# Reordering of stores, fetches and spills on the sync engine's queue in the second half of the feed-forward up projection

A Trainium2 kernel in raw Bass, reviewed for correctness before it was run.

## The reference

~~~python
import numpy as np
import jax
import jax.numpy as jnp
def _softmax(x, axis=-1):
    return jax.nn.softmax(x, axis=axis)
def _gelu(x):
    return jax.nn.gelu(x, approximate=True)
def _silu(x):
    return jax.nn.silu(x)
def _sigmoid(x):
    return jax.nn.sigmoid(x)
def _layernorm(x, axis=-1, eps=1e-05):
    m = jnp.mean(x, axis=axis, keepdims=True)
    v = jnp.var(x, axis=axis, keepdims=True)
    return (x - m) / jnp.sqrt(v + eps)
def _scatter_add(tgt, idx, src, axis=0):
    return tgt.at[idx].add(src)
def _segment_sum(src, seg, n):
    return jax.ops.segment_sum(src, seg, n)
kernel_name = 'mk_xattn_ffn_d1_seqx_r2_a51e40'
def setup_inputs(seed: int=0):
    np.random.seed(seed)
    _w = jnp.asarray
    def _rec_inputs():
        import jax
        import jax.numpy as jnp
        _rk = jax.random.key(seed)
        x = 7.22e-05 + 1 * jax.random.normal(jax.random.fold_in(_rk, 1), (16, 256, 512), jnp.float32)
        _lenS = 256 - jax.random.randint(jax.random.fold_in(_rk, 7), (16,), 0, max(1, 256 // 4) + 1, jnp.int32)
        _lenS2 = 256 - jax.random.randint(jax.random.fold_in(_rk, 8), (16,), 0, max(1, 256 // 4) + 1, jnp.int32)
        _ctx_1024P = jax.random.normal(jax.random.fold_in(_rk, 11), (16, 16, 512), jnp.float32)
        _ctx_1024c = jax.random.dirichlet(jax.random.fold_in(_rk, 511), 0.3 * jnp.ones((16,), jnp.float32), (16, 256))
        _ctx_1024t = jnp.einsum('bsk,bkd->bsd', _ctx_1024c, _ctx_1024P)
        _ctx_1024t = _ctx_1024t * jax.lax.rsqrt(jnp.mean(jnp.square(_ctx_1024t)) + 1e-12) * 0.953939
        ctx_1024 = 4.13588e-05 + 0.999923 * (_ctx_1024t + 0.3 * jax.random.normal(jax.random.fold_in(_rk, 611), (16, 256, 512), jnp.float32))
        return (x, ctx_1024)
    x, ctx_1024 = _rec_inputs()
    def _L0_xattn_setup():
        import jax, jax.numpy as jnp
        import numpy as np
        import math
        B, S, D, H = (4, 1024, 512, 16)
        HD = D // H
        def _rope_tables(seq_len, dim, base=10000.0):
            half = dim // 2
            inv_freq = 1.0 / base ** (jnp.arange(half, dtype=jnp.float32) / half)
            angles = jnp.arange(seq_len, dtype=jnp.float32)[:, None] * inv_freq[None, :]
            return (jnp.cos(angles), jnp.sin(angles))
        def _apply_rope(x, cos, sin):
            half = x.shape[-1] // 2
            x1, x2 = (x[..., :half], x[..., half:])
            c = cos[None, None, :, :]
            s = sin[None, None, :, :]
            return jnp.concatenate([x1 * c - x2 * s, x1 * s + x2 * c], axis=-1)
        key = jax.random.key(seed)
        ks = jax.random.split(key, 7)
        sc = 1.0 / math.sqrt(D)
        return {'Q': jax.random.normal(ks[0], (B, S, D), jnp.float32), 'K': jax.random.normal(ks[1], (B, S, D), jnp.float32), 'V': jax.random.normal(ks[2], (B, S, D), jnp.float32), 'Wq': jax.random.normal(ks[3], (D, D), jnp.float32) * sc, 'bq': jnp.zeros((D,), jnp.float32), 'Wk': jax.random.normal(ks[4], (D, D), jnp.float32) * sc, 'bk': jnp.zeros((D,), jnp.float32), 'Wv': jax.random.normal(ks[5], (D, D), jnp.float32) * sc, 'bv': jnp.zeros((D,), jnp.float32), 'Wo': jax.random.normal(ks[6], (D, D), jnp.float32) * sc, 'bo': jnp.zeros((D,), jnp.float32)}
    _L0_xattn_all = _L0_xattn_setup()
    _L0_xattn_in = {k: v for k, v in _L0_xattn_all.items() if k in ('Wq', 'bq', 'Wk', 'bk', 'Wv', 'bv', 'Wo', 'bo')}
    del _L0_xattn_all
    def _L0_ffn_setup():
        import jax, jax.numpy as jnp
        import numpy as np
        BLOCK = 32
        W_BITS = 4
        ACT_BITS = 16
        def act_qdq(x):
            qmax = 2.0 ** (ACT_BITS - 1) - 1.0
            scale = jnp.maximum(jnp.max(jnp.abs(x)) / qmax, 1e-12)
            return jnp.clip(jnp.round(x / scale), -qmax - 1.0, qmax) * scale
        def fixed_qdq_u16(x):
            scale = 1.0 / 65536.0
            return jnp.clip(jnp.round(x / scale), 0.0, 65535.0) * scale
        def lpbq_dequant(w):
            O, I = w.shape
            qmax = 2.0 ** (W_BITS - 1) - 1.0
            wb = w.reshape(O, I // BLOCK, BLOCK)
            s = jnp.maximum(jnp.max(jnp.abs(wb), axis=-1, keepdims=True) / qmax, 1e-12)
            wq = jnp.clip(jnp.round(wb / s), -qmax - 1.0, qmax) * s
            return wq.reshape(O, I)
        key = jax.random.key(seed)
        k1, k2, k3, k4 = jax.random.split(key, 4)
        B, S, H, I = (2, 2048, 512, 1536)
        x = jax.random.normal(k1, (B, S, H), jnp.float32)
        w_gate = jax.random.normal(k2, (I, H), jnp.float32) * 0.02
        w_up = jax.random.normal(k3, (I, H), jnp.float32) * 0.02
        w_down = jax.random.normal(k4, (H, I), jnp.float32) * 0.02
        return {'x': x, 'w_gate': w_gate, 'w_up': w_up, 'w_down': w_down}
    _L0_ffn_all = _L0_ffn_setup()
    _L0_ffn_in = {k: v for k, v in _L0_ffn_all.items() if k in ('w_gate', 'w_up', 'w_down')}
    del _L0_ffn_all
    return {'x': x, 'ctx_1024': ctx_1024, 'L0_xattn_Wq': _L0_xattn_in['Wq'], 'L0_xattn_bq': _L0_xattn_in['bq'], 'L0_xattn_Wk': _L0_xattn_in['Wk'], 'L0_xattn_bk': _L0_xattn_in['bk'], 'L0_xattn_Wv': _L0_xattn_in['Wv'], 'L0_xattn_bv': _L0_xattn_in['bv'], 'L0_xattn_Wo': _L0_xattn_in['Wo'], 'L0_xattn_bo': _L0_xattn_in['bo'], 'L0_ffn_w_gate': _L0_ffn_in['w_gate'], 'L0_ffn_w_up': _L0_ffn_in['w_up'], 'L0_ffn_w_down': _L0_ffn_in['w_down']}
def reference(x, ctx_1024, L0_xattn_Wq, L0_xattn_bq, L0_xattn_Wk, L0_xattn_bk, L0_xattn_Wv, L0_xattn_bv, L0_xattn_Wo, L0_xattn_bo, L0_ffn_w_gate, L0_ffn_w_up, L0_ffn_w_down):
    import jax
    import jax.numpy as jnp
    def _L0_xattn_ref(Q, K, V, Wq, bq, Wk, bk, Wv, bv, Wo, bo):
        import jax, jax.numpy as jnp
        import numpy as np
        import math
        B, S, D, H = (4, 1024, 512, 16)
        HD = D // H
        def _rope_tables(seq_len, dim, base=10000.0):
            half = dim // 2
            inv_freq = 1.0 / base ** (jnp.arange(half, dtype=jnp.float32) / half)
            angles = jnp.arange(seq_len, dtype=jnp.float32)[:, None] * inv_freq[None, :]
            return (jnp.cos(angles), jnp.sin(angles))
        def _apply_rope(x, cos, sin):
            half = x.shape[-1] // 2
            x1, x2 = (x[..., :half], x[..., half:])
            c = cos[None, None, :, :]
            s = sin[None, None, :, :]
            return jnp.concatenate([x1 * c - x2 * s, x1 * s + x2 * c], axis=-1)
        bs, n, _ = Q.shape
        q = (Q @ Wq.T + bq).reshape(bs, n, H, HD).transpose(0, 2, 1, 3)
        k = (K @ Wk.T + bk).reshape(bs, n, H, HD).transpose(0, 2, 1, 3)
        v = (V @ Wv.T + bv).reshape(bs, n, H, HD).transpose(0, 2, 1, 3)
        cos, sin = _rope_tables(n, HD)
        q = _apply_rope(q, cos, sin)
        k = _apply_rope(k, cos, sin)
        scores = jnp.einsum('bhqd,bhkd->bhqk', q, k) / math.sqrt(HD)
        causal = jnp.tril(jnp.ones((n, n), dtype=bool))
        scores = jnp.where(causal[None, None], scores, -jnp.inf)
        probs = jax.nn.softmax(scores, axis=-1)
        out = jnp.einsum('bhqk,bhkd->bhqd', probs, v)
        out = out.transpose(0, 2, 1, 3).reshape(bs, n, D)
        return out @ Wo.T + bo
    def _L0_ffn_ref(x, w_gate, w_up, w_down):
        import jax, jax.numpy as jnp
        import numpy as np
        BLOCK = 32
        W_BITS = 4
        ACT_BITS = 16
        def act_qdq(x):
            qmax = 2.0 ** (ACT_BITS - 1) - 1.0
            scale = jnp.maximum(jnp.max(jnp.abs(x)) / qmax, 1e-12)
            return jnp.clip(jnp.round(x / scale), -qmax - 1.0, qmax) * scale
        def fixed_qdq_u16(x):
            scale = 1.0 / 65536.0
            return jnp.clip(jnp.round(x / scale), 0.0, 65535.0) * scale
        def lpbq_dequant(w):
            O, I = w.shape
            qmax = 2.0 ** (W_BITS - 1) - 1.0
            wb = w.reshape(O, I // BLOCK, BLOCK)
            s = jnp.maximum(jnp.max(jnp.abs(wb), axis=-1, keepdims=True) / qmax, 1e-12)
            wq = jnp.clip(jnp.round(wb / s), -qmax - 1.0, qmax) * s
            return wq.reshape(O, I)
        x = act_qdq(x)
        up = act_qdq(x @ lpbq_dequant(w_up).T)
        gate = act_qdq(x @ lpbq_dequant(w_gate).T)
        sig = fixed_qdq_u16(jax.nn.sigmoid(gate))
        gate = act_qdq(gate * sig)
        o = act_qdq(gate * up)
        return o @ lpbq_dequant(w_down).T
    x = x + _L0_xattn_ref(_layernorm(x, axis=-1), ctx_1024, ctx_1024, L0_xattn_Wq, L0_xattn_bq, L0_xattn_Wk, L0_xattn_bk, L0_xattn_Wv, L0_xattn_bv, L0_xattn_Wo, L0_xattn_bo)
    x = x + _L0_ffn_ref(_layernorm(x, axis=-1), L0_ffn_w_gate, L0_ffn_w_up, L0_ffn_w_down)
    return x
_drawn_inputs = setup_inputs
def setup_inputs(seed=0):
    import zlib
    import numpy as np
    out = dict(_drawn_inputs(seed))
    spreads = {'L0_xattn_bq': (0.0, 0.433),
     'L0_xattn_bk': (0.0, 0.8),
     'L0_xattn_bv': (0.0, 0.1),
     'L0_xattn_bo': (0.0, 0.1)}
    factors = {}
    for name, (base, spread) in spreads.items():
        noise = np.random.default_rng([zlib.crc32(name.encode()), seed]).standard_normal(out[name].shape)
        drawn = base * np.exp(spread * noise) if base else spread * noise
        out[name] = jnp.asarray(drawn.astype(out[name].dtype))
    for name, factor in factors.items():
        out[name] = (out[name] * factor).astype(out[name].dtype)
    return out
~~~

## The kernel before

This version passed the check below.

Parts that the change does not touch are left out, as marked.

~~~python
from contextlib import ExitStack
import concourse.bass as bass
from concourse import mybir
ALU = mybir.AluOpType
ACT = mybir.ActivationFunctionType
AX = mybir.AxisListType
F32 = mybir.dt.float32
F16 = mybir.dt.float16
BF16 = mybir.dt.bfloat16
I32 = mybir.dt.int32
I16 = mybir.dt.int16
U16 = mybir.dt.uint16
REDUCE = bass.bass_isa.ReduceOp
P = 128
BATCH, SEQ, D = 16, 256, 512
HEADS, HD = 16, 32
INNER = 1536
DC = D // P
TT = SEQ // P
IC = INNER // P
HG = P // HD
GROUPS = HEADS // HG
QBLOCK = 32
LN_EPS = 1e-5
STEP_FLOOR = 1e-12
TINY = 1e-30
EXPONENT = 0x7F800000
SCORE_SCALE = float(HD) ** -0.5
MASKED = -1e30
WMAX = 7.0
QMAX = 32767.0
SIG = 65536.0
HALF_TURN = [(k + HD // 2) % HD for k in range(HD)]
MQ, MK, MV, MO = range(4)
MG, MU, MD = range(3)
RING = 4
GATE_LAG = 3
DOWN_SCAN, DOWN_SCANS = 9, 6
JOINS = ((0, 3), (3, 2)) + tuple((5 + n, 1) for n in range(9))
SUM_SCALE = 2.0 ** -17
HEADROOM = 2.0 ** 4
WHOLE, FIRST, REST = slice(0, D), slice(0, P), slice(P, D)
PARTS = ((MQ, FIRST), (MK, FIRST), (MQ, REST), (MK, REST), (MV, WHOLE), (MO, WHOLE))
# ... lines 44 to 50 left out
class Kilo:
    def __init__(self, tile):
        self.tile = tile
    def __call__(self, at, size, dt, pattern=None, **axes):
        part = self.tile[:, at * 512:(at + size) * 512]
        if dt is not I16:
            part = part.bitcast(dt)
        return part if pattern is None else part.rearrange(pattern, **axes)
PE_LINE = ("S0 PT3-1 V1 YT0-2 PV3-1 QK3 S1 PT0 QK0+1 PV0 YT1-2 S2 O0-1 PT1 QK1+1 XT0+2 O1-1 WT PV1 S3 PT2 XT1+2 "
           "QK2+1 V0+1 PV2")
ACT_LINE = ("xn2_0-2 Vev0 pte3-1 exps0 xn2_1-2 othi3-1 xn0+2 ytev0-2 Vev1 raw3 pte0 exps1 othi0 cthi0+2 cthi1+2 "
            "raw0+1 ytev1-2 exps2 pte1 xthi0+2 raw1+1 whi othi1 pte2 exps3 xthi1+2 xn1+3 raw2+1 othi2")
DVE_LINE = ("otlo2-1 max0 rope2 wqb recip0 wqc otlo3-1 ctlo1+1 peak-2 max1 rope3 bn0+3 recip1 bn1+3 otlo0 max2 "
            "x2_0-1 ctlo0+2 recip2 rope0+1 xtlo0+2 x2_1-1 wlo otlo1 max3 rope1+1 recip3 xtlo1+2 wqa+1")
POOL_LINE = "stat+2 stat2-2 norm3-1 norm0 wdeq res-1 norm1 norm2"
GATE_STEPS = ("wqa", "wqb", "wqc", "wdeq", "WT", "whi", "wlo")
# ... lines 67 to 97 left out
PE_BEGIN = ("MX0 XT0 XT1 QK0 QK1 S0 MX2 MX1 QK2 V1 S1 XT0+1 XT1+1 QK3 V0 QK0+1 PT0 S2 PV0 PT1 QK1+1 S3 PV1 XT0+2 "
            "XT1+2 MX3 PT2 QK2+1 V0+1 PV2")
ACT_BEGIN = ("sumw0 sumc sumw1 xn0 xn1 xthi0 hi0 cthi1 cthi0 xthi1 hi1 hi2 hi3 sumc+1 raw0 sumw2 sumw3 raw1 xn1+1 "
# ... lines 101 to 103 left out
DVE_BEGIN = ("bn0 bn1 scale0 xtlo0 lo0 ctlo1 ctlo0 xtlo1 lo1 bn1+1 lo2 lo3 bn0+1 rope0 max0 scale2 scale1 rope1 "
             "recip0 bn0+2 lo4 max1 xtlo1+1 xtlo0+1 bn1+2 ctlo1+1 ctlo0+1 rope2 recip1 rope3 max2 otlo0 rope0+1 "
             "lo5 recip2 max3 otlo1 xtlo0+2 xtlo1+2 scale3 bn0+3 bn1+3 recip3 rope1+1 ctlo0+2")
POOL_BEGIN = "stat stat+1 norm0 stat+2 norm1 norm2"
SUM_AT = (("pte", 0), ("pte", 1))
LATE_SETS = [(2 * k - 3, k) for k in range(2, BATCH // 2)]
PE_AFTER = {(i, "S", 3): [("MX", 2 + k, 0)] for i, k in LATE_SETS}
PE_AFTER[DOWN_SCAN + DOWN_SCANS, "S", 2] = [("MX", 10, 0)]
ACT_AFTER = {}
# ... lines 113 to 117 left out
DVE_AFTER = {(i, "max", 3): [("scale", 2 + k, 0)] for i, k in LATE_SETS}
DVE_AFTER[DOWN_SCAN + DOWN_SCANS, "max", 2] = [("scale", 10, 0)]
PE_PLAN = whole_plan(PE_BEGIN, PE_LINE, PE_AFTER)
ACT_PLAN = whole_plan(ACT_BEGIN, ACT_LINE, ACT_AFTER)
DVE_PLAN = whole_plan(DVE_BEGIN, DVE_LINE, DVE_AFTER)
POOL_PLAN = whole_plan(POOL_BEGIN, POOL_LINE, {})
PE_COUNT, ACT_COUNT, DVE_COUNT, POOL_COUNT = (counts_of(p) for p in (PE_PLAN, ACT_PLAN, DVE_PLAN, POOL_PLAN))
FILLS = {"QK": 1, "PT": 3, "PV": 1, "XT": 1, "V": 1, "O": 1, "YT": 1, "WT": 1, "MX": 1}
SUM_TURN = {}
# ... lines 127 to 137 left out
BANK = banks_of_fills()
def attend(nc, io, keep):
    with ExitStack() as ctx:
        def buf(name, shape, dt):
            return ctx.enter_context(nc.sbuf_tensor(name, shape, dt))
        def sem(name):
            return ctx.enter_context(nc.semaphore(name))
# ... lines 145 to 204 left out
        score_banks = ctx.enter_context(nc.psum_tensor("score_banks", [P, HG, D], F32))
        banks = ctx.enter_context(nc.psum_tensor("ring_banks", [P, RING, D], F32))
        ident = keep["ident"]
        Q_COL, K_COL, V_COL, O_COL, D_COL = 0, 1, 3, 4, 13
# ... lines 209 to 703 left out
N = 512
TOK = BATCH * SEQ
NG = TOK // N
W2 = 2 * N
PIECES = TOK // W2
NP = IC * PIECES
PAIRS = IC // 2
TG = N // P
# ... lines 712 to 719 left out
def quantum(dve, link, sc, what, unit=None):
    if unit is not None:
        link(dve.tensor_tensor(sc["top"], sc["top"], unit, ALU.mult))
    link(dve.tensor_scalar(sc[what + "_step"], sc["top"], 1.0 / QMAX, STEP_FLOOR, ALU.mult, ALU.max))
    link(dve.reciprocal(sc[what + "_per"], sc[what + "_step"]))
def chain_slots():
    first = [[] for _ in range(NP)]
    second = [[] for _ in range(NP)]
    T1, T2 = 28, 20
    for c in range(NP):
        first[c * T1 // NP].append(c)
        second[T1 + c * T2 // NP].append(c)
    return first, second
ND = NP // 2
U_RING = 9
FAR_PLACES = {0: 0, 1: 4, 2: 1, 3: 5, 4: 2, 5: 6, 8: 3}
NEAR_PLACES = {6: 0, 7: 1}
def unit_slot(u):
    return PIECES + u * 7 // 4
def feed_forward(nc, io, keep):
    with ExitStack() as ctx:
        def buf(name, shape, dt):
            return ctx.enter_context(nc.sbuf_tensor("ffn_" + name, shape, dt))
        def sem(name):
            return ctx.enter_context(nc.semaphore("ffn_" + name))
        sc = Scales(buf("scales", [P, len(Scales.names)], F32))
        peaks = buf("peaks", [P, 2 * NP], F32)
        rises = buf("rises", [P, NP], F32)
        act_peaks = buf("act_peaks", [P, NP + 1], F32)
        out_peaks = buf("out_peaks", [P, 2, NP], F32)
        crest = buf("crest", [P, 2], F32)
        crest_gate = buf("crest_gate", [P, 1], I16)
        crest_sig = buf("crest_sig", [P, 1], U16)
        run = buf("run", [P, 8], F32)
        block_max = buf("block_max", [P, D // QBLOCK], F32)
        step = buf("step", [P, 2, D // QBLOCK], F32)
        per_step = buf("per_step", [P, D // QBLOCK], F32)
        row_step = buf("row_step", [P, 1], F32)
        row_inv = buf("row_inv", [P, 1], F32)
        qg = keep["qg"]
        row_back = buf("row_back", [P, 2 * IC], F32)
        wide = Kilo(buf("wide", [P, 64 * 512], I16))
        rest = Kilo(buf("rest", [P, 24 * 512], I16))
        ring = Kilo(buf("ring", [P, 16 * 512], I16))
        u_steps = buf("u_steps", [P, 2, W2], I16)
        xq = wide(0, 64, F16, "p (s n c t) -> p s n c t", s=2, n=NG, c=DC)
        xt_in = keep["xt_all"]
        spread = rest(4, 1, F32)[:, 0:P]
        kept = qg[:, :].bitcast(F32).rearrange("p (k t) -> p k t", t=W2)
        steps_of_piece = qg[:, :].rearrange("p (s t) -> p s t", t=W2)
        w = rest(0, 4, F16, "p (b s c o) -> p b s c o", b=2, s=2, c=DC)
        stage = rest(4, 12, F32, "p (b t) -> p b t", b=3)
        sig_steps = rest(16, 8, U16, "p (b t) -> p b t", b=4)
        chain = ring(0, 16, F32, "p (b t) -> p b t", b=4)
        x_steps = ring(0, 8, I16, "p (b c t) -> p b c t", b=2, c=DC)
        w_raw = ring(8, 4, F32, "p (b t) -> p b t", b=2)
        w_deq = ring(12, 4, F32, "p (b t) -> p b t", b=2)
        w_q = rest(20, 1, I16)
        parts = rest(16, 4, F16, "p (b s c o) -> p b s c o", b=2, s=2, c=DC)
        far = wide(0, 56, F32, "p (b t) -> p b t", b=7)
        near = ring(0, 16, F32, "p (b t) -> p b t", b=2)
        u_more = wide(56, 8, I16, "p (b t) -> p b t", b=2)
        oq = wide(0, 48, F16, "p (g s m t) -> p g s m t", g=2, s=2, m=IC)
        y = wide(48, 8, F32, "p (t d) -> p t d", t=TG)
        o_steps = wide(56, 4, I16, "p (b a t) -> p b a t", b=2, a=2)
        w_down_units = rest(0, 24, F16, "p (u s c o) -> p u s c o", u=IC, s=2, c=DC)
        w_down = w_down_units.rearrange("p (r k) s c o -> p s k c r o", k=IC // DC)
        du_steps = u_steps[:, :, :].rearrange("p b (a t) -> p b a t", a=2)
        du = ring(0, 16, F32, "p (b a t) -> p b a t", b=4, a=2)
        banks = ctx.enter_context(nc.psum_tensor("ffn_banks", [P, 4, 2, N], F32))
        unread = banks[:, 0:2, :, :].rearrange("p b h n -> p (b h n)")
        down_banks = banks[:, :, :, :].rearrange("p (g a) h n -> p g (a h) n", g=2)
        x_scaled, x_rounded, xq_ready = sem("x_scaled"), sem("x_rounded"), sem("xq_ready")
        w_in = [sem(f"w_in{b}") for b in range(2)]
        filled, staged, peaked = sem("filled"), sem("staged"), sem("peaked")
        stored = [sem(f"stored{b}") for b in range(3)]
        raw_in = [sem(f"raw_in{b}") for b in range(2)]
        w_rounded, w_dequantised, w_turned = sem("w_rounded"), sem("w_dequantised"), sem("w_turned")
        w_hi, w_split = sem("w_hi"), sem("w_split")
        parts_stored = [sem(f"parts_stored{b}") for b in range(2)]
        joined, top_spread, top_ready = sem("joined"), sem("top_spread"), sem("top_ready")
        u_backed = sem("u_backed")
        g_scaled, a_scaled, u_scaled = sem("g_scaled"), sem("a_scaled"), sem("u_scaled")
        gate_in = [sem(f"gate_in{b}") for b in range(2)]
        crested, crest_step = sem("crested"), sem("crest_step")
        g_steps, sig_ready, act_peaked = sem("g_steps"), sem("sig_ready"), sem("act_peaked")
        sig_stored = [sem(f"sig_stored{b}") for b in range(2)]
        sig_back = [sem(f"sig_back{b}") for b in range(4)]
        sig2_ready, sig2_used, a_steps = sem("sig2_ready"), sem("sig2_used"), sem("a_steps")
        u_in = [sem(f"u_in{b}") for b in range(U_RING)]
        u_rounded, u_peaked, a_sized = sem("u_rounded"), sem("u_peaked"), sem("a_sized")
        a_out = [sem(f"a_out{b}") for b in range(4)]
        a_back = [[sem(f"a_back{q}_{j}") for j in range(2)] for q in range(PAIRS)]
        w_down_in = [sem(f"w_down_in{k}") for k in range(IC // DC)]
        du_in = [sem(f"du_in{b}") for b in range(4)]
        du_rounded, o_rounded, split = sem("du_rounded"), sem("o_rounded"), sem("split")
        summed_in = [sem(f"x2_loaded{t}") for t in range(TG)]
        down_filled, summed = sem("down_filled"), sem("summed")
        y_stored = [sem(f"y_stored{t}") for t in range(TG)]
        dve_step = sem("dve_step")
        block = ctx.enter_context(nc.Block())
        first, second = chain_slots()
        unit_at = [unit_slot(u) for u in range(2 * IC)]
        gate_pieces = io["gates"].rearrange("m p (j c) -> m j p c", c=W2)
        up_pieces = io["ups"].rearrange("m p (j c) -> m j p c", c=W2)
        up_doubles = io["ups"].rearrange("m p (j c) -> m j p c", c=2 * W2)
        up_pairs = io["ups"].rearrange("(q a) p (n c) -> n q p a c", a=2, c=N)
        x2_tiles = io["x2"].rearrange("b (t p) d -> (b t) p d", p=P)
        out_tiles = io["out"].rearrange("b (t p) d -> (b t) p d", p=P)
        def is_kept(s):
            return s < NP and s % 2 == 0
        stage_uses = [s for s in range(2 * NP) if not is_kept(s)]
        stage_turn = {s: k for k, s in enumerate(stage_uses)}
        def stage_of(s):
            return kept[:, s // 2, :] if is_kept(s) else stage[:, stage_turn[s] % 3, :]
        def pair_of(s):
            return s % 3 if s < NP else (s - NP + 3) % 4
        def was_stored(eng, s):
            k = stage_turn[s]
            eng.wait_ge(stored[k % 3], 16 * (k // 3 + 1))
        double_order = [ND - 1] + list(range(0, ND - 1, 2)) + list(range(1, ND - 1, 2))
        signs_doubles = io["signs"].rearrange("m p (j c) -> m j p c", c=2 * W2)
        signs_pairs = io["signs"].rearrange("(q a) p (j c) -> q j p a c", a=2, c=W2)
        a_pairs = qg[:, :].rearrange("p (q a j c) -> p q j a c", a=2, j=PIECES, c=W2)
        doubles = qg[:, :].rearrange("p (d t) -> p d t", t=2 * W2)
        size_slots = [[] for _ in range(NP + 1)]
        for c, t in [(c, t) for t in range(NP) for c in second[t]]:
            if c % 2:
                size_slots[min(t + 3, NP)].append(c // 2)
        def u_place(r):
            return near[:, NEAR_PLACES[r], :] if r in NEAR_PLACES else far[:, FAR_PLACES[r], :]
        def u_of(k):
            return u_steps[:, :, :].rearrange("p b t -> p (b t)") if k % 3 == 0 else u_more[:, k % 3 - 1, :]
        def sig_place(c):
            k = c // 2
            half = k // 2 % 2
            return chain[:, c % 4, half * N:(half + 1) * N].bitcast(U16)
        @block.sync
        def _(sp):
            def load_w(m):
                if m >= IC:
                    u = m - IC
                    sp.wait_ge(parts_stored[u % 2], 16 * (u // 2 + 1))
                if m >= 2:
                    sp.wait_ge(filled, PIECES * (m - 1))
                sp.dma_start(w[:, m % 2], io["w_parts"][m]).then_inc(w_in[m % 2], 16)
            def load_raw(u):
                if u >= 2:
                    sp.wait_ge(w_rounded, u - 1)
                sp.dma_start(w_raw[:, u % 2, :], io["ffn_w"][IC + u]).then_inc(raw_in[u % 2], 16)
            def store_piece(s):
                sp.wait_ge(staged, s + 1)
                k = stage_turn[s]
                dst = gate_pieces[s // PIECES, s % PIECES] if s < NP else up_pieces[(s - NP) // PIECES, s % PIECES]
                sp.dma_start(dst, stage[:, k % 3, :]).then_inc(stored[k % 3], 16)
            def load_gate(c):
                was_stored(sp, c)
                if c >= 4:
                    sp.wait_ge(act_peaked, c - 3)
                else:
                    sp.wait_ge(w_turned, 2 * IC)
                sp.dma_start(chain[:, c % 4, :], gate_pieces[c // PIECES, c % PIECES]).then_inc(gate_in[c % 4 // 2], 16)
            def spill(c):
                sp.wait_ge(act_peaked, c + 1)
                sp.dma_start(io["sigs"][c // 2], sig_steps[:, c % 4, :]).then_inc(sig_stored[c % 4 // 2], 16)
            def fetch(c):
                k = c // 2
                sp.wait_ge(sig_stored[k % 2], 16 * (k // 2 + 1))
                if k < 4:
                    sp.wait_ge(act_peaked, NP - 2 + 2 * (k % 2))
                else:
                    sp.wait_ge(a_steps, c - 7)
                sp.dma_start(sig_place(c), io["sigs"][k]).then_inc(sig_back[k % 4], 16)
            def load_again(k):
                r, d = (k - 1) % U_RING, double_order[k]
                for c in (2 * d, 2 * d + 1):
                    was_stored(sp, NP + c)
                if k > U_RING:
                    sp.wait_ge(u_rounded, k - U_RING + 1)
                else:
                    sp.wait_ge(a_steps, NP)
                sp.dma_start(u_place(r), up_doubles[d // 2, d % 2]).then_inc(u_in[r], 16)
            def store_signed(d):
                sp.wait_ge(a_steps, 2 * d + 2)
                sp.dma_start(signs_doubles[d // 2, d % 2], doubles[:, d, :]).then_inc(a_out[d % 4], 16)
            def load_signed(q, j):
                last = max(double_order.index(2 * m + j // 2) for m in (2 * q, 2 * q + 1))
                sp.wait_ge(u_peaked, last + 1)
                for d in (4 * q + j // 2, 4 * q + 2 + j // 2):
                    sp.wait_ge(a_out[d % 4], 16 * (d // 4 + 1))
                sp.dma_start(a_pairs[:, q, j], signs_pairs[q, j]).then_inc(a_back[q][j % 2], 16)
            for b in range(2):
                load_w(b)
            for u in range(2):
                load_raw(u)
            for s in range(NP):
                if s % PIECES == 0 and s > 0:
                    load_w(s // PIECES + 1)
                if not is_kept(s):
                    store_piece(s)
                for u in range(2 * IC):
                    if unit_at[u] + 1 == s and u + 2 < 2 * IC:
                        load_raw(u + 2)
                    if unit_at[u] + 3 == s:
                        sp.wait_ge(w_split, u + 1)
                        sp.dma_start(io["w_parts"][IC + u], parts[:, u % 2]).then_inc(parts_stored[u % 2], 16)
            for c in (1, 3):
                load_gate(c)
            for t in range(NP):
                s = NP + t
                if t % PIECES == 0 and s // PIECES + 1 < 2 * IC:
                    load_w(s // PIECES + 1)
                for c in first[t]:
                    if c % 2 and c >= 5:
                        load_gate(c)
                    if c % 2 and c >= 3:
                        spill(c - 2)
                for c in second[t]:
                    if c == 0:
                        spill(NP - 1)
                        for b in (1, 3, 5, 7):
                            fetch(b)
                    if c % 2 and c + 8 < NP:
                        fetch(c + 8)
                        store_signed(c // 2)
                store_piece(s)
            for d in range((NP - 8) // 2, ND):
                store_signed(d)
            for k in [7, 8] + list(range(10, 13)):
                load_again(k)
            for b in range(2):
                sp.wait_ge(parts_stored[b], 16 * IC)
            for b in range(3):
                last = [k for k in range(len(stage_uses)) if k % 3 == b][-1]
                sp.wait_ge(stored[b], 16 * (last // 3 + 1))
            sp.wait_ge(u_rounded, 1)
            for m in range(IC):
                k, r = divmod(m, DC)
                unit = r * (IC // DC) + k
                sp.dma_start(w_down_units[:, unit], io["w_parts"][2 * IC + unit]).then_inc(w_down_in[k], 16)
            for k in range(13, ND):
                load_again(k)
            for q in range(PAIRS):
                load_signed(q, 0)
            def load_u(g, q):
                r = g * PAIRS + q
                if r < 4:
                    sp.wait_ge(u_rounded, 17 + r // 2)
                else:
                    sp.wait_ge(du_rounded, r - 3)
                sp.dma_start(du[:, r % 4], up_pairs[g, q]).then_inc(du_in[r % 4], 16)
            def load_x2(g, t):
                if g > 0:
                    sp.wait_ge(y_stored[t], 16 * g)
                else:
                    sp.wait_ge(u_peaked, ND)
                sp.dma_start(y[:, t, :], x2_tiles[g * TG + t]).then_inc(summed_in[t], 16)
            def store_y(g, t):
                sp.wait_ge(summed, g * TG + t + 1)
                sp.dma_start(out_tiles[g * TG + t], y[:, t, :]).then_inc(y_stored[t], 16)
            for g in range(NG + 2):
                for q in range(PAIRS):
                    if g < NG:
                        load_u(g, q)
                    if g < 2 * (PIECES - 1) and g % 2 == 0:
                        load_signed(q, g // 2 + 1)
                    if g >= 2 and q == 0:
                        for t in range(TG):
                            load_x2(g - 2, t)
                    if g >= 2 and q >= 2:
                        store_y(g - 2, q - 2)
            for t in range(TG):
                sp.wait_ge(y_stored[t], 16 * NG)
        @block.tensor
        def _(pe):
            def turn_unit(u):
                pe.wait_ge(w_dequantised, u + 1)
                if u >= 2:
                    pe.wait_ge(w_split, u - 1)
                for c in range(DC):
                    last = pe.transpose(banks[:, 3, u % 2, c * P:(c + 1) * P], w_deq[:, u % 2, c * P:(c + 1) * P],
                                        keep["ident"][:, :])
                last.then_inc(w_turned, 1)
            def piece(s):
                m, j = divmod(s, PIECES)
                if j == 0:
                    pe.wait_ge(w_in[m % 2], 16 * (m // 2 + 1))
                if s < NP:
                    if s >= 3:
                        pe.wait_ge(staged, s - 2)
                elif s == NP:
                    pe.wait_ge(w_split, 2 * IC)
                elif s < NP + 4:
                    pe.wait_ge(staged, s - 3)
                else:
                    pe.wait_ge(staged, s - 3)
                for half in range(2):
                    n = 2 * j + half
                    if m == 0:
                        pe.wait_ge(xq_ready, n + 1)
                    k = 0
                    for c in range(DC):
                        for wp, xp in ((0, 0), (0, 1), (1, 0)):
                            last = pe.matmul(banks[:, pair_of(s), half, :], w[:, m % 2, wp, c, :], xq[:, xp, n, c, :],
                                             start=(k == 0), stop=(k == 3 * DC - 1))
                            k += 1
                last.then_inc(filled, 1)
            pe.wait_ge(joined, 1)
            pe.matmul(banks[:, 3, 0, 0:P], keep["ones"][:, :], spread, start=True, stop=True).then_inc(top_spread, 1)
            for s in range(NP):
                piece(s)
                for u in range(2 * IC):
                    if unit_at[u] + 2 == s:
                        turn_unit(u)
            for s in range(NP, 2 * NP):
                piece(s)
            def three(g, m, t, start, stop):
                wk, c = divmod(m, DC)
                for k, (op, wp) in enumerate(((0, 0), (1, 0), (0, 1))):
                    last = pe.matmul(down_banks[:, g % 2, t, :], oq[:, g % 2, op, m, t * P:(t + 1) * P],
                                     w_down[:, wp, wk, c], start=(start and k == 0), stop=(stop and k == 2))
                return last
            for g in range(NG - 1):
                if g < 2:
                    pe.wait_ge(staged, 2 * NP)
                else:
                    pe.wait_ge(summed, TG * (g - 1))
                for m in range(IC):
                    if m % 2 == 0:
                        pe.wait_ge(split, g * PAIRS + m // 2 + 1)
                    if g == 0 and m % DC == 0:
                        pe.wait_ge(w_down_in[m // DC], 16 * DC)
                    for t in range(TG):
                        last = three(g, m, t, m == 0, m == IC - 1)
                        if m == IC - 1:
                            last.then_inc(down_filled, 1)
            g = NG - 1
            pe.wait_ge(summed, TG * (g - 1))
            pe.wait_ge(split, NG * PAIRS)
            for t in range(TG):
                for m in range(IC):
                    last = three(g, m, t, m == 0, m == IC - 1)
                last.then_inc(down_filled, 1)
        @block.scalar
        def _(act):
            def round_x(n):
                if n >= 2:
                    act.wait_ge(xq_ready, n - 1)
                act.activation(x_steps[:, n % 2], xt_in[:, n], ACT.Copy, scale=sc["x_per"]).then_inc(x_rounded, 1)
            def evacuate(s):
                act.wait_ge(filled, s + 1)
                if not is_kept(s):
                    k = stage_turn[s]
                    if k >= 3:
                        act.wait_ge(peaked, stage_uses[k - 3] + 1)
                        act.wait_ge(stored[k % 3], 16 * (k // 3))
                act.activation(stage_of(s), banks[:, pair_of(s)].rearrange("p h n -> p (h n)"), ACT.Copy,
                               scale=row_back[:, s // PIECES:s // PIECES + 1]).then_inc(staged, 1)
            act.wait_ge(x_scaled, 1)
            round_x(0)
            round_x(1)
            for s in range(NP):
                if s + 1 < PIECES:
                    round_x(2 * s + 2)
                    round_x(2 * s + 3)
                evacuate(s)
                for u in range(2 * IC):
                    if unit_at[u] + 3 == s:
                        act.wait_ge(w_turned, u + 1)
                        if u >= 2:
                            act.wait_ge(parts_stored[u % 2], 16 * (u // 2))
                        act.activation(parts[:, u % 2, 0].rearrange("p c o -> p (c o)"), banks[:, 3, u % 2, :],
                                       ACT.Copy).then_inc(w_hi, 1)
            def sizes(d):
                act.wait_ge(a_out[d % 4], 16 * (d // 4 + 1))
                act.activation(doubles[:, d, :], doubles[:, d, :], ACT.Abs).then_inc(a_sized, 1)
            def load_early(k):
                r, d = (k - 1) % U_RING, double_order[k]
                for c in (2 * d, 2 * d + 1):
                    was_stored(act, NP + c)
                act.dma_start(u_place(r), up_doubles[d // 2, d % 2]).then_inc(u_in[r], 16)
            act.wait_ge(u_backed, 1)
            for t in range(NP):
                evacuate(NP + t)
                for k in range(1, U_RING + 1):
                    if k - 1 in FAR_PLACES and t == NP - PIECES + FAR_PLACES[k - 1] % 4:
                        load_early(k)
                for c in first[t]:
                    if c == 0:
                        act.wait_ge(g_scaled, 1)
                        act.activation(crest_gate[:, :], crest[:, 0:1], ACT.Copy, scale=sc["g_per"]).then_inc(crest_step, 1)
                        act.wait_ge(crest_step, 1)
                        act.activation(crest[:, 1:2], crest_gate[:, :], ACT.Sigmoid, scale=sc["g_step"]).then_inc(crested, 1)
                    if c % 2:
                        act.wait_ge(gate_in[c % 4 // 2], 16 * (c // 4 + 1))
                        src = chain[:, c % 4, :]
                    else:
                        act.wait_ge(peaked, c + 1)
                        src = kept[:, c // 2, :]
                    act.activation(steps_of_piece[:, c, :], src, ACT.Copy, scale=sc["g_per"]).then_inc(g_steps, 1)
                    act.wait_ge(g_steps, c + 1)
                    if c >= 4:
                        act.wait_ge(act_peaked, c - 3)
                    act.activation(chain[:, c % 4, :], steps_of_piece[:, c, :], ACT.Sigmoid,
                                   scale=sc["g_step"]).then_inc(sig_ready, 1)
                for c in second[t]:
                    if c % 2:
                        continue
                    if c < 4:
                        act.wait_ge(act_peaked, NP - 3 + c)
                    else:
                        act.wait_ge(sig2_used, c // 2 - 1)
                    act.activation(chain[:, c % 4, :], steps_of_piece[:, c, :], ACT.Sigmoid,
                                   scale=sc["g_step"]).then_inc(sig2_ready, 1)
                for d in size_slots[t]:
                    sizes(d)
            late = [d for d in size_slots[NP] if d != ND - 1]
            act.wait_ge(u_scaled, 1)
            for k in range(ND):
                if k == 0:
                    src = stage[:, 1:3, :].rearrange("p b t -> p (b t)")
                else:
                    r = (k - 1) % U_RING
                    act.wait_ge(u_in[r], 16 * ((k - 1) // U_RING + 1))
                    src = u_place(r)
                if k >= 3:
# ... lines 1146 to 1171 left out
        def _(dve):
# ... lines 1173 to 1241 left out
            for t in range(NP):
# ... lines 1243 to 1257 left out
                if NP - 1 in first[t]:
# ... lines 1259 to 1261 left out
                    link(dve.tensor_tensor(sc["a_fold"], sc["a_unit"], sc["a_per"], ALU.mult))
                for c in second[t]:
                    if c % 2:
                        dve.wait_ge(sig_back[c // 2 % 4], 16 * (c // 8 + 1))
# ... lines 1266 to 1320 left out
def build(nc, io):
    def scratch(name, shape, dt):
        return nc.dram_tensor(name + "_dram", shape, dt, kind="Internal").ap()
# ... lines 1324 to 1329 left out
    with ExitStack() as ctx:
        keep = {
            "qg": ctx.enter_context(nc.sbuf_tensor("qg", [P, NP * W2], I16)),
            "ident": ctx.enter_context(nc.sbuf_tensor("ident", [P, P], F32)),
            "x2_peaks": ctx.enter_context(nc.sbuf_tensor("x2_peaks", [P, BATCH], F32)),
            "ones": ctx.enter_context(nc.sbuf_tensor("ones", [P, P], F32)),
            "row_power": ctx.enter_context(nc.sbuf_tensor("row_power", [P, 2 * IC], F32)),
            "down_inv": ctx.enter_context(nc.sbuf_tensor("down_inv", [P, 1], F32)),
            "down_half": ctx.enter_context(nc.sbuf_tensor("down_half", [P, 1], F32)),
# ... lines 1339 to 1342 left out
def kernel(x, ctx_1024, L0_xattn_Wq, L0_xattn_bq, L0_xattn_Wk, L0_xattn_bk, L0_xattn_Wv, L0_xattn_bv,
# ... lines 1344 to 1354 left out
    arrays = {
# ... lines 1356 to 1364 left out
        "tables": np.stack([np.tile(np.concatenate(t), (heads, 1))[:, None, :] * scales
# ... lines 1366 to 1369 left out
    io = {k: nc.dram_tensor(f"in_{k}", v.shape, F32, kind="ExternalInput").ap() for k, v in arrays.items()}
    io["out"] = nc.dram_tensor("out_y", (BATCH, SEQ, D), F32, kind="ExternalOutput").ap()
# ... lines 1372 to 1375 left out
~~~

## The change

While the up projection runs, the sync engine stores each staged piece to DRAM and also feeds the second sigmoid pass: it spills and fetches sigmoid steps and stores signed activations. The change issues a slot's piece store ahead of that slot's second-pass traffic, most of whose commands wait on the vector engine's `a_steps`. The piece's store is then not held up by that slot's second-pass commands on the sync engine's queue. Slots with no second-pass work keep their order.

~~~diff
--- before.py
+++ after.py
@@ -933,17 +933,20 @@
                     if c % 2 and c >= 5:
                         load_gate(c)
                     if c % 2 and c >= 3:
                         spill(c - 2)
+                if second[t]:
+                    store_piece(s)
                 for c in second[t]:
                     if c == 0:
                         spill(NP - 1)
                         for b in (1, 3, 5, 7):
                             fetch(b)
                     if c % 2 and c + 8 < NP:
                         fetch(c + 8)
                         store_signed(c // 2)
-                store_piece(s)
+                if not second[t]:
+                    store_piece(s)
             for d in range((NP - 8) // 2, ND):
                 store_signed(d)
             for k in [7, 8] + list(range(10, 13)):
                 load_again(k)
~~~

## The check

The check is the build for the chip, then a run in the instruction-level simulator with its race detector on. The run must end, and the outputs must be finite and agree with the reference within bounds. The ways it can end:

A. it passes
B. a data race: two accesses to the same memory (SBUF, PSUM or DRAM) that nothing orders, a PSUM bank conflict among them
C. a semaphore race: a wait that different increments can meet, or an increment or clear that is not ordered with a wait and can change what the wait sees
D. deadlock or hang: instructions wait on each other for ever, whether the build finds the cycle, the simulator stops, or the run times out
E. NaN or inf turns up in an output or on the way
F. wrong values: finite, but they differ from the reference by more than the check allows
G. a read of memory that was never written or still holds another tile's data, or an access out of bounds
H. the build refuses the kernel: no space, an operand or instruction that the hardware rules do not allow, or a check of the builder such as low-precision accumulation
I. the chip stops the program with an error

## The review, before the run

Sizes: `IC`=12, `PIECES`=4, `NP`=48, `ND`=24. `chain_slots` fills `first[0..27]` and `second[28..47]`, so only slots 28 to 47 change. When `second[t]` is empty its loop does nothing, so the two guards amount to "store before the second loop". Each slot issues exactly one `store_piece(s)`, and the store order over s is unchanged.

**Deadlock: the first thing to fear, because SP now blocks on `staged` before it issues the fetches.**
- `store_piece(48+t)` needs `evacuate(48+t)`, the first work of ACT's slot t. That needs `filled` of piece s, and `peaked` and `stored` of piece s-3 from slot t-3, plus ACT's slot t-1.
- Slot 28: `second[28]`=[0,1,2]. The store waits for `staged`>=77. ACT's slot 27 handles only c=47. Its gate load was issued in SP slot 27, and `spill(47)` and `fetch(1)` are not among its needs. The store completes its wait, then the spill and the fetches of 1, 3, 5 and 7 follow.
- Slots 29 and 30: ACT c=4 waits for `sig2_used`>=1, which is DVE c=0 and needs no fetch. ACT c=6 waits for 2, which is DVE c=2 behind c=1 and `fetch(1)`, already issued in SP slot 28.
- Later slots: `fetch(c+8)` goes out in the slot of c, three or four slots before DVE needs it.
- `sizes(d)` in ACT slot t waits on `a_out` from `store_signed(d)`, issued in SP slot t-3. The store in SP slot t depends only on ACT slots up to t-1, hence on `store_signed` from slot t-4 or earlier. The last one inside the loop is d=19: SP slot 44, ACT slot 47. d=20 to 23 are in `size_slots[NP]`, after ACT's loop. No cycle.

**Staging buffers.** `evacuate` still waits for `peaked` and `16 * (k // 3)` on `stored[k % 3]`. Each store waits for its own `staged`, so one store per semaphore is in flight. The last turns are 69, 70 and 71, so the final waits are for 384 on each semaphore, as before. The u phase reads `stage[:, 1:3]`, turns 70 and 71, unchanged.

**Orderings the old position gave by accident.** A completed store used to imply that `a_steps` had passed that slot's odd c. Possible users of that implication:
- The chain halves: `fetch` waits for `a_steps >= c - 7` itself. ACT's even slots wait for `act_peaked` or `sig2_used`.
- `doubles[:, d]`: the store waits for `a_steps >= 2d+2`, and ACT's in-place Abs waits for `a_out`.
- `sigs` in DRAM: `fetch` waits for `sig_stored`.
- `far` over `xq`: the loads follow the evacuation of the last piece that reads each region. `near` over `chain` waits for `a_steps >= NP`.
- `ups` in DRAM: `load_early` and `load_again` use `was_stored`, and `load_u` follows SP's final waits on `stored`.
- Weights: `load_w` keeps its place and its `filled` wait.

None depends on the moved store.

**Least trusted: `a_out[d % 4]`.** `store_signed(0)` goes out in slot 28 and `store_signed(4)` (c=9) in slot 31, on the same semaphore. ACT's `sizes(0)` waits for 16 late in slot 31, and nothing makes `store_signed(4)` wait for that. The DMA page of the Trainium skill warns that two DMAs in flight on one semaphore can fill each other's count.

The old order had the same missing explicit edge and passed. It did place `store_piece(76)` behind `store_signed(0)`, so `stored`, waited on by `evacuate(79)`, gave an indirect hint of completion. That hint is now lost for pairs three slots apart. For pairs four slots apart the new order has an edge, because the store ahead waits for an evacuation that follows `sizes(d)`. Both stores are on one queue. Three slots hold 72 matmuls with 512 columns, about 15 µs at the skill's warm rate, against a few µs for a 512 KiB store. A report here is possible but unlikely.

`sig_back` and `sig_stored` keep their explicit guards. Shapes, dtypes, indices, numerics, initialisation and instruction legality are untouched.

Chances: A 86%, B 3%, C 6%, D 3%, E 0.3%, F 0.7%, G 0.5%, H 0.3%, I 0.2%.

Forecast: A

## The result

The version failed with a semaphore race.

~~~text
SemaphoreRace: SP (I-10749) increments semaphore 209:ffn_a_out0 from 16 to 32 and is not ordered after Activation (I-15666)'s wait for it >= 16, which can be met by SP (I-10723) (incremented it to 16) and also by this update: on hardware the wait may pass after either.
~~~

## The repair

A later version passed the same check. Against the failing version:

~~~diff
--- before.py
+++ after.py
@@ -802,19 +802,19 @@
         g_scaled, a_scaled, u_scaled = sem("g_scaled"), sem("a_scaled"), sem("u_scaled")
         gate_in = [sem(f"gate_in{b}") for b in range(2)]
         crested, crest_step = sem("crested"), sem("crest_step")
         g_steps, sig_ready, act_peaked = sem("g_steps"), sem("sig_ready"), sem("act_peaked")
         sig_stored = [sem(f"sig_stored{b}") for b in range(2)]
         sig_back = [sem(f"sig_back{b}") for b in range(4)]
         sig2_ready, sig2_used, a_steps = sem("sig2_ready"), sem("sig2_used"), sem("a_steps")
         u_in = [sem(f"u_in{b}") for b in range(U_RING)]
         u_rounded, u_peaked, a_sized = sem("u_rounded"), sem("u_peaked"), sem("a_sized")
-        a_out = [sem(f"a_out{b}") for b in range(4)]
+        a_out = [sem(f"a_out{b}") for b in range(8)]
         a_back = [[sem(f"a_back{q}_{j}") for j in range(2)] for q in range(PAIRS)]
         w_down_in = [sem(f"w_down_in{k}") for k in range(IC // DC)]
         du_in = [sem(f"du_in{b}") for b in range(4)]
         du_rounded, o_rounded, split = sem("du_rounded"), sem("o_rounded"), sem("split")
         summed_in = [sem(f"x2_loaded{t}") for t in range(TG)]
         down_filled, summed = sem("down_filled"), sem("summed")
         y_stored = [sem(f"y_stored{t}") for t in range(TG)]
         dve_step = sem("dve_step")
         block = ctx.enter_context(nc.Block())
@@ -895,24 +895,24 @@
                 for c in (2 * d, 2 * d + 1):
                     was_stored(sp, NP + c)
                 if k > U_RING:
                     sp.wait_ge(u_rounded, k - U_RING + 1)
                 else:
                     sp.wait_ge(a_steps, NP)
                 sp.dma_start(u_place(r), up_doubles[d // 2, d % 2]).then_inc(u_in[r], 16)
             def store_signed(d):
                 sp.wait_ge(a_steps, 2 * d + 2)
-                sp.dma_start(signs_doubles[d // 2, d % 2], doubles[:, d, :]).then_inc(a_out[d % 4], 16)
+                sp.dma_start(signs_doubles[d // 2, d % 2], doubles[:, d, :]).then_inc(a_out[d % 8], 16)
             def load_signed(q, j):
                 last = max(double_order.index(2 * m + j // 2) for m in (2 * q, 2 * q + 1))
                 sp.wait_ge(u_peaked, last + 1)
                 for d in (4 * q + j // 2, 4 * q + 2 + j // 2):
-                    sp.wait_ge(a_out[d % 4], 16 * (d // 4 + 1))
+                    sp.wait_ge(a_out[d % 8], 16 * (d // 8 + 1))
                 sp.dma_start(a_pairs[:, q, j], signs_pairs[q, j]).then_inc(a_back[q][j % 2], 16)
             for b in range(2):
                 load_w(b)
             for u in range(2):
                 load_raw(u)
             for s in range(NP):
                 if s % PIECES == 0 and s > 0:
                     load_w(s // PIECES + 1)
                 if not is_kept(s):
@@ -1088,19 +1088,19 @@
                 evacuate(s)
                 for u in range(2 * IC):
                     if unit_at[u] + 3 == s:
                         act.wait_ge(w_turned, u + 1)
                         if u >= 2:
                             act.wait_ge(parts_stored[u % 2], 16 * (u // 2))
                         act.activation(parts[:, u % 2, 0].rearrange("p c o -> p (c o)"), banks[:, 3, u % 2, :],
                                        ACT.Copy).then_inc(w_hi, 1)
             def sizes(d):
-                act.wait_ge(a_out[d % 4], 16 * (d // 4 + 1))
+                act.wait_ge(a_out[d % 8], 16 * (d // 8 + 1))
                 act.activation(doubles[:, d, :], doubles[:, d, :], ACT.Abs).then_inc(a_sized, 1)
             def load_early(k):
                 r, d = (k - 1) % U_RING, double_order[k]
                 for c in (2 * d, 2 * d + 1):
                     was_stored(act, NP + c)
                 act.dma_start(u_place(r), up_doubles[d // 2, d % 2]).then_inc(u_in[r], 16)
             act.wait_ge(u_backed, 1)
             for t in range(NP):
                 evacuate(NP + t)
~~~

## Which parts matter

Each of these was run through the same check:

- only the part of the repair at lines 904 to 904 (from `sp.dma_start(signs_doubles[d // 2, d % 2], doubles[:, d, :]).then_inc(`) of the failing version: was refused by the build ("IndexError: list index out of range /   line 1345, in build: feed_forward(nc, io, keep) /   line 857, in feed_forward: @block.sync")
- only the part of the repair at lines 909 to 909 (from `sp.wait_ge(a_out[d % 4], 16 * (d // 4 + 1))`) of the failing version: was refused by the build ("IndexError: list index out of range /   line 1345, in build: feed_forward(nc, io, keep) /   line 857, in feed_forward: @block.sync")
- only the part of the repair at lines 1097 to 1097 (from `act.wait_ge(a_out[d % 4], 16 * (d // 4 + 1))`) of the failing version: was refused by the build ("IndexError: list index out of range /   line 1345, in build: feed_forward(nc, io, keep) /   line 1066, in feed_forward: @block.scalar")
- the repair without its part at lines 811 to 811 (from `a_out = [sem(f"a_out{b}") for b in range(4)]`) of the failing version: was refused by the build ("IndexError: list index out of range /   line 1345, in build: feed_forward(nc, io, keep) /   line 857, in feed_forward: @block.sync")
- the repair without its part at lines 909 to 909 (from `sp.wait_ge(a_out[d % 4], 16 * (d // 4 + 1))`) of the failing version: deadlocked ("DeadlockException: Deadlock detected! / simulate(): machine quiescent with 5 timeline(s) still parked — deadlock: /   core 0 I-10970: parked on SemWait { wait: SyncWait { sync_type: semaphore, id: 209, ant_name: Some("ffn_a_out0"), wait_mode: sem_ge_imm, wait_value: Some(64), wait_reg: None }, receive_overhead_ns: 0 }")
- the repair without its part at lines 1097 to 1097 (from `act.wait_ge(a_out[d % 4], 16 * (d // 4 + 1))`) of the failing version: deadlocked ("DeadlockException: Deadlock detected! / simulate(): machine quiescent with 55 timeline(s) still parked — deadlock: /   core 0 I-10775: parked on SemWait { wait: SyncWait { sync_type: semaphore, id: 160, ant_name: Some("ffn_staged"), wait_mode: sem_ge_imm, wait_value: Some(84), wait_reg: None }, receive_overhead_ns: 0 }")

## Why

The fault is in semaphore `a_out[d % 4]`, and the moved store exposes it. The semaphore is raised by `store_signed` on SP and awaited by `sizes` on ACT.

**The two increments and the wait.** `store_signed(d)` is issued for odd c, with d = c // 2. `chain_slots` puts c in slot 28 + c * 20 // 48, so c=1 falls in slot 28 and c=9 in slot 31. Index 0 is raised by d=0 first (to 16), then by d=4 (16 to 32). These are SP I-10723 and SP I-10749. ACT's only wait for 16 on that semaphore is in `sizes(0)`, which `size_slots` places in slot 31, after `evacuate(79)` and after the sigmoid of c=8.

**The increment is not ordered after the wait.** Before `store_signed(4)` in slot 31, SP now runs `store_piece(79)`, which waits for `evacuate(79)`. That evacuation comes before `sizes(0)` in the same ACT slot. `a_steps >= 10` reaches back to ACT's sigmoid of c=8, which also comes before it. So nothing SP waits for follows ACT's wait.

**What the change removed.** The old order had no edge from the wait to the second increment either; its last store before `store_signed(4)` was 78, which is weaker. What it seems to have had instead is an order from the first increment to the wait. SP issued `store_signed(0)` and then `store_piece(76)`. Piece 79 is turn 55, and `evacuate(79)` waits for `stored[1]` >= 288, which is the end of store 76. If store 76 ends only after the DMA ahead of it on the same queue, `a_out[0]` is already 16 when ACT reaches `sizes(0)`.

In the new order store 76 goes first. The next store behind `store_signed(0)` is 77, and its end is awaited in `evacuate(80)`, one ACT slot after `sizes(0)`. The wait for 16 is then a real wait that either increment can meet, as the message says.

The same loss applies to every d issued in the loop. It matters where d and d+4 lie three slots apart, such as 0 and 4, 1 and 5, 2 and 6. Where they lie four apart, the store ahead of `store_signed(d+4)` waits for an evacuation that follows `sizes(d)`.

**The repair** puts eight semaphores in place of four. The next user of an index is then d+8, six or seven slots later, or after the loop for d=20 to 23. SP must pass `store_piece` of that slot first, and the evacuation it awaits follows `sizes(d)` in ACT's order. Now each increment is ordered after the wait on the previous one, so this is a cure and keeps the new store order.

All four edited lines belong together:
- Each of the three use lines alone, and the repair without the list of eight, fails with "IndexError: list index out of range".
- Without line 909, SP waits in `load_signed` for `a_out0` >= 64 (d=12). Index 0 gets only d=0, 8 and 16, which makes 48.
- Without line 1097, ACT in slot 34 stands in `sizes(4)`, after `evacuate(82)`, waiting for 32 on index 0. The second increment there is now `store_signed(8)`, in SP slot 35 behind `store_piece(83)`. That store waits for `staged` >= 84, which ACT would give only in slot 35.
- The repair without line 904 was not run. Indices 4 to 7 would never be raised.

**Not settled.** The queue-order rule by which the old version passed is inferred from the two results; the checker's rule is not shown. Later pairs with the same gap are counted from the code only, since the message names one pair.

## On a chip

It could do harm. The Trainium skill's page "DMA: Bandwidth & Descriptors" says that two DMAs in flight on one semaphore can satisfy a wait before the first has finished. ACT's in-place Abs could then overwrite `doubles[:, 0, :]` while its store still reads it, and signs would be lost in `io["signs"]`; whether the first store could still be in flight three slots later was not run. The same page says that completion is not FIFO per issuing engine.

## The review in hindsight

The review found the very place: `a_out[d % 4]`, `store_signed(0)` against `store_signed(4)`, `sizes(0)` in slot 31, and the edge through `stored` and `evacuate(79)` that the change drops. It still chose A, with 6% on C.

The step that went wrong is the comfort taken from "The old order had the same missing explicit edge and passed." The sentence is true, but the old version most likely passed by another edge, which the review itself called an "indirect hint of completion". It did not ask whether that hint was the only order there was.

It then set "about 15 µs at the skill's warm rate" against a store's length. That is an argument from time, and no wait in the code enforces it.

Following the code one step further shows that edge gone. The first store behind `store_signed(0)` is now 77, awaited in `evacuate(80)`, which follows `sizes(0)`. Its own sentence "nothing makes `store_signed(4)` wait for that" closes the other side. The earlier line "None depends on the moved store" counts `doubles[:, d]` as guarded by `a_out` and leaves out the loss that its last section names. The deadlock trace was sound.

## What to carry to other kernels

When a DMA moves to the other side of another on one queue, list every wait on either one's completion and ask what else the check may have taken that completion to prove. For each semaphore shared in rotation, find an edge, such as one from the wait to the next increment or one from the first increment to the wait; elapsed time is not one, and on a chip the end of a later DMA on the same queue does not always prove the end of an earlier one. If the rotation is too short for the new order, lengthen it, and change the list, the increments and every threshold together, because two of the partial edits run here deadlocked.
